# A change to a kernel

A Trainium2 kernel in raw Bass. Each change is traced through the code before it is run; then its result is given, and at the end why.

## The inputs

From the reference program:

~~~python
kernel_name = 'mk_perceiver_d1_seqx_r2_924c67'
~~~

The reference program's inputs, by name, type and shape:

~~~text
x: float32 [16, 128, 512]
ctx_1024: float32 [16, 2048, 512]
L0_xattn_wq: float32 [512, 512]
L0_xattn_bq: float32 [512]
L0_xattn_wk: float32 [512, 512]
L0_xattn_bk: float32 [512]
L0_xattn_wv: float32 [512, 512]
L0_xattn_bv: float32 [512]
L0_xattn_wo: float32 [512, 512]
L0_xattn_bo: float32 [512]
L0_attn_ln1_scale: float32 [512]
L0_attn_ln1_bias: float32 [512]
L0_attn_wq: float32 [512, 16, 32]
L0_attn_wk: float32 [512, 16, 32]
L0_attn_wv: float32 [512, 16, 32]
L0_attn_wo: float32 [16, 32, 512]
L0_attn_ln2_scale: float32 [512]
L0_attn_ln2_bias: float32 [512]
L0_attn_w1: float32 [512, 2048]
L0_attn_b1: float32 [2048]
L0_attn_w2: float32 [2048, 512]
L0_attn_b2: float32 [512]
L0_ffn_w_gate: float32 [1408, 512]
L0_ffn_w_up: float32 [1408, 512]
L0_ffn_w_down: float32 [512, 1408]
~~~

## The kernel

This version passes the check below. Parts that the changes do not touch are left out, as marked.

~~~python
import numpy as np
import concourse.bass as bass
from concourse import mybir
from contextlib import ExitStack
F32 = mybir.dt.float32
F32R = mybir.dt.float32r
ACT = mybir.ActivationFunctionType
ALU = mybir.AluOpType
AX = mybir.AxisListType
P = 128
B, S, D = 16, 128, 512
KEYS = 2048
# ... lines 13 to 20 left out
START = 1
# ... lines 22 to 73 left out
def split_matmul(pe, out, lhs, rhs, first=True, last=True):
# ... lines 75 to 225 left out
class Tile:
    def __init__(self, n, k):
        self.n, self.k = n, k
    def back(self, d):
        return Tile(self.n + (self.k - d) // UNROLL, (self.k - d) % UNROLL)
# ... lines 231 to 236 left out
def pipeline(nc, eng, step, depth, first=0):
# ... lines 238 to 244 left out
def written_out(step, depth, first=0):
# ... lines 246 to 249 left out
def drain(s):
    return s.k if isinstance(s.n, int) and s.n == B // UNROLL else None
def self_stage(nc, sc, banks, att, x, wo, bo, ln1, w_qkv, wo2, ln2, resid, y2, id_t, ones, set_up, set_before):
    stage = Stage()
# ... lines 254 to 261 left out
    causal = sc.at("s_causal", [P, S], F32, 205)
    half = sc.at("s_half", [P, 1], F32, 205.5)
    st = sc.at("s_st", [P, 3, 12], F32, 205.625)
    rstd = sc.at("s_rstd", [P, 3], F32, 205.875)
    eps_t = sc.at("s_eps", [P, 1], F32, 205.9375)
    x_t = sc.at("s_x", [P, 2, D], F32, 191)
    attT = [sc.at(f"s_attT{k}", [P, 2, D], F32R, kb) for k, kb in enumerate((187, 195))]
    yn = sc.at("s_yn", [P, D], F32, 87)
    ys = sc.at("s_ys", [P, D], F32, 89)
    xbo = [sc.at(f"s_xbo{k}", [P, D], F32, kb) for k, kb in enumerate((91, 7))]
    u = [sc.at(f"s_u{k}", [P, D], F32, kb) for k, kb in enumerate((95, 9, 11, 13))]
    x1 = [sc.at(f"s_x1_{k}", [P, D], F32, kb) for k, kb in enumerate((93, 15, 17, 19))]
    y = sc.at("s_y", [P, 2, D], F32, 1)
    am = sc.at("s_am", [P, HG, DC, S], F32, 49)
    yT = [sc.at(f"s_yT{k}", [P, D], F32R, 57 + 2 * k) for k in range(2)]
    v_t = sc.at("s_v", [P, 2, D], F32, 61)
    phi_q, relu_k = sc.at("s_phi_q", [P, D], F32, 65), sc.at("s_relu_k", [P, D], F32, 67)
    qT, kT = sc.at("s_qT", [P, D], F32, 69), sc.at("s_kT", [P, D], F32, 71)
    rden, an = sc.at("s_rden", [P, D], F32, 73), sc.at("s_an", [P, D], F32, 75)
    anT = [sc.at(f"s_anT{k}", [P, D], F32R, 77 + 2 * k) for k in range(2)]
    xm, zn, zs = (sc.at(f"s_{n}", [P, D], F32, kb) for n, kb in (("xm", 81), ("zn", 83), ("zs", 5)))
    z_out = sc.at("s_z_out", [P, 2, D], F32, 21)
    r_out = sc.at("s_r_out", [P, 2, D], F32, 25)
    bank = [banks[:, k] for k in (0, 7, 6, 2, 3, 4, 5, 1)]
    wload = [sc.sem(f"s_wload{k}") for k in range(2)]
    w_hi, w_ready, rows_loaded = sc.sem("s_w_hi"), sc.sem("s_w_ready"), sc.sem("s_rows")
    att_loaded = [sc.sem(f"s_att_loaded{k}") for k in range(2)]
    x_loaded = [sc.sem(f"s_x_loaded{k}") for k in range(2)]
    xbo_ready, m1 = sc.sem("s_xbo_ready"), sc.sem("s_m1")
    x1_ready, u_ready = sc.sem("s_x1_ready"), sc.sem("s_u_ready")
    linked = [sc.sem(f"s_linked{k}") for k in range(3)]
    var = [sc.sem(f"s_var{k}") for k in range(3)]
    rstd_ready = [sc.sem(f"s_rstd{k}") for k in range(3)]
    yn_ready, ys_ready, y_ready = sc.sem("s_yn"), sc.sem("s_ys"), sc.sem("s_y_ready")
    t2, yT_hi, yT_lo, qkv = sc.sem("s_t2"), sc.sem("s_yT_hi"), sc.sem("s_yT_lo"), sc.sem("s_qkv")
    q_ready, k_ready, v_ready = sc.sem("s_q_ready"), sc.sem("s_k_ready"), sc.sem("s_v_ready")
    t3, qT_ready, kT_ready = sc.sem("s_t3"), sc.sem("s_qT_ready"), sc.sem("s_kT_ready")
    a_done, am_ready, nd = sc.sem("s_a_done"), sc.sem("s_am_ready"), sc.sem("s_nd")
    rden_ready, an_ready, anT_hi, anT_lo = (sc.sem(f"s_{n}") for n in ("rden", "an_ready", "anT_hi", "anT_lo"))
    m3, xm_ready, r_ready, zn_ready, zs_ready, z_ready = (
        sc.sem(f"s_{n}") for n in ("m3", "xm", "r_ready", "zn", "zs", "z_ready"))
    z_stored = [sc.sem(f"s_z_stored{k}") for k in range(2)]
    r_stored = [sc.sem(f"s_r_stored{k}") for k in range(2)]
    att_v = att.rearrange("(n k) p h d -> n k p h d", k=UNROLL)
    x_v, resid_v, y2_v = (a.rearrange("(n k) s d -> n k s d", k=UNROLL) for a in (x, resid, y2))
    def load_weights(sp, n):
        if n > 1:
            sp.wait_ge(w_ready, START + 1 + DC * (n - 2))
        sp.dma_start(w_raw[n % 2][:], weights[n]).then_inc(wload[n % 2], 16)
    def load_output_bias(sp):
        sp.dma_start(rows["bo"][:], bo.to_broadcast([P, D])).then_inc(rows_loaded, 16)
    def load_first_rows(sp):
        sp.wait_ge(rows_loaded, START + 16)
        for name, src in (("s1", ln1[0]), ("b1", ln1[1])):
            sp.dma_start(rows[name][:], src.to_broadcast([P, D])).then_inc(rows_loaded, 16)
    def load_last_rows(sp):
        for name, src in (("s2", ln2[0]), ("b2", ln2[1])):
            sp.dma_start(rows[name][:], src.to_broadcast([P, D])).then_inc(rows_loaded, 16)
    def load_tile(sp, s):
        await_count(sp, m1, s.count(plus=-1))
        sp.dma_start(attT[s.ring(2)][:].bitcast(F32), att_v[s.n][s.k]).then_inc(att_loaded[s.ring(2)], 16)
        await_count(sp, xbo_ready, s.count(plus=-1))
        sp.dma_start(x_t[:, s.ring(2)], x_v[s.n][s.k]).then_inc(x_loaded[s.ring(2)], 16)
    def sync(sp, store_last):
        def step(s):
            if s.exists():
                load_tile(sp, s)
            if s.count() == LAST_AT + 1:
                store_last()
            if s.count() == B - 3:
                stage.after.load_weights(sp, 0)
                stage.after.load_weights(sp, 1)
# ... lines 334 to 340 stand in the diff
                sp.wait_ge(r_ready, START + e.count(plus=1))
                sp.dma_start(resid_v[e.n][e.k], r_out[:, e.ring(2)]).then_inc(r_stored[e.ring(2)], 16)
                sp.wait_ge(z_ready, START + e.count(plus=1))
                sp.dma_start(y2_v[e.n][e.k], z_out[:, e.ring(2)]).then_inc(z_stored[e.ring(2)], 16)
        written_out(step, 4, first=2)
    def constants(pool):
        pool.memset(eps_t[:], eps_k).then_inc(set_up, 1)
        pool.memset(half[:], -0.5).then_inc(set_up, 1)
        pool.memset(causal[:], 1.0).then_inc(set_up, 1)
        pool.wait_ge(set_up, START + set_before + 3)
        pool.affine_select(out=causal[:], in_=causal[:], compare_op=ALU.is_ge, fill=0.0, base=0,
                           pattern=[[1, S]], channel_multiplier=-1).then_inc(set_up, 1)
    def split_output_weights(pool, one):
        pool.wait_ge(wload[0], START + 16)
        pool.tensor_tensor(w_t[0][0][:], w_raw[0][:], one[:].to_broadcast([P, DC, D]), ALU.mult).then_inc(w_hi, 1)
        pool.wait_ge(w_hi, START + 1)
        pool.tensor_tensor(w_t[0][1][:], w_raw[0][:], w_t[0][0][:].bitcast(F32), ALU.subtract).then_inc(w_ready, 1)
    def rsqrt(pool, k, s):
        pool.wait_ge(var[k], START + s.count(plus=1))
        pool.tensor_tensor(rstd[:, k:k + 1], st[:, k, 10:11], half[:], ALU.pow).then_inc(rstd_ready[k], 1)
    def pool_step(pool, s, await_room=None, add_last_bias=None):
        if s.exists():
            pool.wait_ge(x_loaded[s.ring(2)], START + s.back(s.ring(2)).count(8, 16))
            if nth(s, 0):
                pool.wait_ge(rows_loaded, START + 16)
            await_count(pool, x1_ready, s.count(plus=-1))
            pool.tensor_tensor(xbo[s.ring(2)][:], x_t[:, s.ring(2)], rows["bo"][:], ALU.add).then_inc(xbo_ready, 1)
            rsqrt(pool, 0, s)
            rsqrt(pool, 1, s)
            pool.wait_ge(yn_ready, START + s.count(plus=1))
            if nth(s, 0):
                pool.wait_ge(rows_loaded, START + 48)
            pool.tensor_tensor(ys[:], yn[:], rows["s1"][:], ALU.mult).then_inc(ys_ready, 1)
            pool.wait_ge(ys_ready, START + s.count(plus=1))
            await_count(pool, t2, s.count(plus=-1))
            if await_room:
                await_room()
            pool.tensor_tensor(y[:, s.ring(2)], ys[:], rows["b1"][:], ALU.add).then_inc(y_ready, 1)
        e = s.back(3)
        if e.exists():
            pool.wait_ge(xm_ready, START + e.count(plus=1))
            await_count(pool, r_stored[e.ring(2)], e.back(e.ring(2)).count(8))
            pool.tensor_tensor(r_out[:, e.ring(2)], xm[:], x1[e.k][:], ALU.add).then_inc(r_ready, 1)
            rsqrt(pool, 2, e)
            pool.wait_ge(zn_ready, START + e.count(plus=1))
            if nth(e, 0):
                pool.wait_ge(rows_loaded, START + 80)
            pool.tensor_tensor(zs[:], zn[:], rows["s2"][:], ALU.mult).then_inc(zs_ready, 1)
            pool.wait_ge(zs_ready, START + e.count(plus=1))
            await_count(pool, z_stored[e.ring(2)], e.back(e.ring(2)).count(8))
            pool.tensor_tensor(z_out[:, e.ring(2)], zs[:], rows["b2"][:], ALU.add).then_inc(z_ready, 1)
        if add_last_bias and s.count() == LAST_AT:
            add_last_bias()
    def gpsimd(pool, add_last_bias):
        def step(s):
            if drain(s) is not None:
                for f in ((1,), (2, 3), ())[drain(s)]:
                    stage.after.weights_lo(pool, f)
            pool_step(pool, s, add_last_bias=add_last_bias)
            if s.count() == B - 1:
                stage.after.weights_lo(pool, 0)
        written_out(step, 3, first=1)
    def weights_hi(act, n, c):
        if (n, c) == (1, 0):
            act.wait_ge(w_hi, START + 1)
        act.wait_ge(wload[n % 2], START + 16 * (n // 2 + 1))
        act.activation(w_t[n][0][:, c], w_raw[n % 2][:, c], ACT.Copy).then_inc(w_hi, 1)
    def turned_hi(act, e):
        act.wait_ge(t2, START + e.count(plus=1))
        act.activation(yT[0][:], bank[1], ACT.Copy).then_inc(yT_hi, 1)
    def attention_hi(act, e):
        act.wait_ge(an_ready, START + e.count(plus=1))
        await_count(act, m3, e.count())
        act.activation(anT[0][:], an[:], ACT.Copy).then_inc(anT_hi, 1)
    def query_features(act, e):
        act.wait_ge(qkv, START + e.count(3, 1))
        act.activation(phi_q[:], bank[0], ACT.Relu).then_inc(q_ready, 1)
    def key_features(act, e):
        act.wait_ge(qkv, START + e.count(3, 2))
        act.activation(relu_k[:], bank[1], ACT.Relu).then_inc(k_ready, 1)
    def value_rows(act, e):
        act.wait_ge(qkv, START + e.count(3, 3))
# ... lines 423 to 431 left out
    def act_step(act, s):
        e1, e3 = s.back(1), s.back(3)
        if e1.exists() and not nth(e1, 0) and drain(s) is None:
# ... lines 435 to 439 left out
        if e1.exists():
            query_features(act, e1)
            if drain(s) == 0:
# ... lines 443 to 448 left out
    def scalar(act):
        def step(s):
            act_step(act, s)
            if drain(s) == 1:
# ... lines 453 to 457 left out
            if drain(s) == 2:
                act.wait_ge(stage.after.loaded, START + 32)
                stage.after.gelu(act, 0, 0)
        weights_hi(act, 4, 2)
        weights_hi(act, 4, 3)
        act_step(act, Tile(0, 1))
        written_out(step, 3, first=2)
    def stats(dve, k, src, s):
        row_stats(dve, src, st[:, k], 1e-5 if k == 0 else 1e-6, linked[k], START + s.count(STAT_LINKS), var[k])
    def normalise(dve, k, dst, src, s, done):
        dve.wait_ge(rstd_ready[k], START + s.count(plus=1))
        dve.tensor_scalar(dst, src, st[:, k, 8:9], rstd[:, k:k + 1], ALU.subtract, ALU.mult).then_inc(done, 1)
    def weights_lo(dve, n, c):
        if (n, c) == (1, 0):
            dve.wait_ge(w_ready, START + 1)
        dve.wait_ge(w_hi, START + 1 + DC * (n - 1) + c + 1)
        dve.tensor_tensor(w_t[n][1][:, c], w_raw[n % 2][:, c], w_t[n][0][:, c].bitcast(F32),
                          ALU.subtract).then_inc(w_ready, 1)
    def mask_products(dve, e):
        dve.wait_ge(a_done, START + e.count(plus=1))
        mask = causal[:].rearrange("p (g s) -> p g s", g=1).to_broadcast([P, 2 * DC, S])
        for j in range(0, HG, 2):
            dve.tensor_tensor(am[:, j:j + 2].rearrange("p j g s -> p (j g) s"),
                              banks[:, 2 + j:4 + j].rearrange("p j (g s) -> p (j g) s", g=DC), mask,
                              ALU.mult).then_inc(am_ready, 1)
    def add_input(dve, s):
        dve.wait_ge(m1, START + s.count(plus=1))
        dve.wait_ge(xbo_ready, START + s.count(plus=1))
        await_count(dve, r_ready, s.count(plus=-3))
        dve.tensor_tensor(x1[s.k][:], bank[2], xbo[s.ring(2)][:], ALU.add).then_inc(x1_ready, 1)
        dve.wait_ge(x1_ready, START + s.count(plus=1))
        stats(dve, 0, x1[s.k][:], s)
    def scale_input(dve, s):
        normalise(dve, 0, u[s.k][:], x1[s.k][:], s, u_ready)
        dve.wait_ge(u_ready, START + s.count(plus=1))
        stats(dve, 1, u[s.k][:], s)
    def normalise_input(dve, s):
        await_count(dve, ys_ready, s.count())
        normalise(dve, 1, yn[:], u[s.k][:], s, yn_ready)
    def turned_lo(dve, e):
        dve.wait_ge(yT_hi, START + e.count(plus=1))
        dve.tensor_tensor(yT[1][:], bank[1], yT[0][:].bitcast(F32), ALU.subtract).then_inc(yT_lo, 1)
    def attention_lo(dve, e):
        dve.wait_ge(anT_hi, START + e.count(plus=1))
        dve.tensor_tensor(anT[1][:], an[:], anT[0][:].bitcast(F32), ALU.subtract).then_inc(anT_lo, 1)
    def add_attention(dve, e):
        await_count(dve, zn_ready, e.count())
        await_count(dve, r_ready, e.count())
        dve.wait_ge(m3, START + e.count(plus=1))
        dve.tensor_tensor(xm[:], bank[2], u[e.k][:], ALU.add).then_inc(xm_ready, 1)
    def output_norm(dve, e):
        dve.wait_ge(xm_ready, START + e.count(plus=1))
        stats(dve, 2, xm[:], e)
        await_count(dve, zs_ready, e.count())
        normalise(dve, 2, zn[:], xm[:], e, zn_ready)
    def invert(dve, e):
        dve.wait_ge(nd, START + e.count(plus=1))
        dve.reciprocal(rden[:], bank[4]).then_inc(rden_ready, 1)
    def scale_attention(dve, e):
        dve.wait_ge(rden_ready, START + e.count(plus=1))
        await_count(dve, anT_lo, e.count())
        dve.tensor_tensor(an[:], bank[3], rden[:], ALU.mult).then_inc(an_ready, 1)
    def dve_step(dve, s):
        e1, e2, e3 = s.back(1), s.back(2), s.back(3)
        if e3.exists():
            invert(dve, e3)
        if e1.exists() and not nth(e1, 0) and drain(s) is None:
            turned_lo(dve, e1)
        if e3.exists():
            scale_attention(dve, e3)
        if s.exists():
            add_input(dve, s)
# ... lines 530 to 537 stand in the diff
        if e2.exists():
            if nth(e2, 0):
                dve.wait_ge(set_up, START + set_before + 4)
            mask_products(dve, e2)
        if drain(s) == 1:
            for j in range(MT):
                stage.after.input_lo(dve, 0, j, stage.after.first_tr[j])
        if s.exists():
            normalise_input(dve, s)
        if e3.exists():
            add_attention(dve, e3)
            if drain(s) != 1:
                output_norm(dve, e3)
        if s.count() == B - 1:
            turned_lo(dve, s)
    def vector(dve, invert_last, normalise_last):
        def step(s):
            dve_step(dve, s)
            if nth(s, 2):
                weights_lo(dve, 4, 2)
                weights_lo(dve, 4, 3)
            if LAST_AT - DC <= s.count() < LAST_AT:
                invert_last(s.count() - (LAST_AT - DC))
            if s.count() == LAST_AT:
                normalise_last()
        dve_step(dve, Tile(0, 1))
        written_out(step, 3, first=2)
    def transposes(pe, dst, src, done):
        for c in range(DC):
            mm = pe.transpose(dst[:, c * P:(c + 1) * P], src[:, c * P:(c + 1) * P], id_t[:])
        mm.then_inc(done, 1)
    def query_keys(pe, e):
        pe.wait_ge(qT_ready, START + e.count(plus=1))
        pe.wait_ge(kT_ready, START + e.count(plus=1))
        await_count(pe, an_ready, e.count())
        for g in range(DC):
            cols = slice(g * P, (g + 1) * P)
            for j in range(HG):
                rows_j = slice(j * DH, (j + 1) * DH)
                mm = pe.matmul(bank[3 + j][:, cols], kT[rows_j, cols], qT[rows_j, cols], start=True, stop=True)
        mm.then_inc(a_done, 1)
    def product(pe, dst, lhs, n, e, done):
        w = w_t[n]
        if nth(e, 0):
            pe.wait_ge(w_ready, START + 1 + DC * n)
        for c in range(DC):
            mm = split_matmul(pe, dst, [a[:, c * P:(c + 1) * P] for a in lhs], [a[:, c] for a in w],
                              c == 0, c == DC - 1)
        mm.then_inc(done, 1)
    def input_product(pe, s):
        pe.wait_ge(att_loaded[s.ring(2)], START + s.back(s.ring(2)).count(8, 16))
        await_count(pe, xm_ready, s.count(plus=-3))
        product(pe, bank[2], [attT[s.ring(2)][:, k] for k in range(2)], 0, s, m1)
    def turn_input(pe, e):
        pe.wait_ge(y_ready, START + e.count(plus=1))
        await_count(pe, k_ready, e.count())
        transposes(pe, bank[1], y[:, e.ring(2)], t2)
    def queries(pe, e):
        pe.wait_ge(yT_lo, START + e.count(plus=1))
        await_count(pe, q_ready, e.count())
        product(pe, bank[0], yT, 1, e, qkv)
    def keys(pe, e):
        product(pe, bank[1], yT, 2, e, qkv)
    def values(pe, e):
        await_count(pe, v_ready, e.count())
        product(pe, bank[7], yT, 3, e, qkv)
    def turn_features(pe, e):
        pe.wait_ge(q_ready, START + e.count(plus=1))
        await_count(pe, am_ready, e.count(2))
        transposes(pe, bank[5], phi_q[:], t3)
        pe.wait_ge(k_ready, START + e.count(plus=1))
        transposes(pe, bank[6], relu_k[:], t3)
    def output_product(pe, s, e):
        pe.wait_ge(anT_hi, START + e.count(plus=1))
        pe.wait_ge(anT_lo, START + e.count(plus=1))
        pe.wait_ge(x1_ready, START + (s.count(plus=1) if s.exists() else B))
        if not s.exists():
            await_count(pe, xm_ready, e.count())
        product(pe, bank[2], anT, 4, e, m3)
    def attend(pe, e):
        pe.wait_ge(v_ready, START + e.count(plus=1))
        pe.wait_ge(am_ready, START + e.count(2, 2))
        for g in range(DC):
            for j in range(HG):
                mm = pe.matmul(bank[3][j * DH:(j + 1) * DH, g * P:(g + 1) * P],
                               v_t[:, e.ring(2), g * P + j * DH:g * P + (j + 1) * DH], am[:, j, g],
                               start=True, stop=True)
        for j in range(HG):
            mm = pe.matmul(bank[4][j * DH:(j + 1) * DH, :], ones[:],
                           am[:, j].rearrange("p g s -> p (g s)"), start=True, stop=True)
        mm.then_inc(nd, 1)
    def tensor(pe, await_banks):
        def step(s):
            e1, e2, e3 = s.back(1), s.back(2), s.back(3)
            turn_input(pe, e1)
            input_product(pe, s)
            queries(pe, e1)
            query_keys(pe, e2)
            if e3.exists():
                output_product(pe, s, e3)
            keys(pe, e1)
            values(pe, e1)
            if s.count() == B - 1:
                turn_input(pe, s)
            attend(pe, e2)
            turn_features(pe, e1)
        def drain_first(s):
            e1, e2, e3 = s.back(1), s.back(2), s.back(3)
            queries(pe, e1)
            query_keys(pe, e2)
            output_product(pe, s, e3)
            keys(pe, e1)
            attend(pe, e2)
            values(pe, e1)
            turn_features(pe, e1)
        def drain_second(s):
            e2, e3 = s.back(2), s.back(3)
            pe.wait_ge(v_ready, START + B)
            for j in range(3):
                stage.after.turn(pe, 0, j, stage.after.first_tr[j])
            query_keys(pe, e2)
            output_product(pe, s, e3)
            pe.wait_ge(stage.after.yT_lo, START + 1)
            stage.after.turn(pe, 0, 3, stage.after.first_tr[3])
            attend(pe, e2)
            pe.wait_ge(stage.after.yT_lo, START + MT)
            stage.after.hidden(pe, 0, 0, first=True)
            stage.after.hidden(pe, 0, 1, first=True)
        queries(pe, Tile(0, 0))
        keys(pe, Tile(0, 0))
        values(pe, Tile(0, 0))
        await_banks()
        turn_features(pe, Tile(0, 0))
        for n in range(2, B):
            step(Tile(n // UNROLL, n % UNROLL))
        drain_first(Tile(B // UNROLL, 0))
        drain_second(Tile(B // UNROLL, 1))
        output_product(pe, Tile(B // UNROLL, 2), Tile(B // UNROLL, 2).back(3))
    stage.load_output_bias, stage.split_output_weights = load_output_bias, split_output_weights
    stage.load_weights, stage.load_first_rows, stage.load_last_rows, stage.load_tile = (
        load_weights, load_first_rows, load_last_rows, load_tile)
    stage.constants, stage.pool_step, stage.rows_loaded = constants, pool_step, rows_loaded
    stage.weights_hi, stage.turned_hi = weights_hi, turned_hi
    stage.weights_lo, stage.turned_lo = weights_lo, turned_lo
    stage.add_input, stage.scale_input, stage.normalise_input = add_input, scale_input, normalise_input
# ... lines 683 to 689 stand in the diff
                    q_all, shifts, attT, resid, y2, w1, b1, w2, b2, w_ff, x2, wq_ff, out):
    NS = NKC * DC
    ADDS = NS - DC
    TWINS = NS // 2
    APART = 3
    LAST = B - 1
    ALONE = 9
    WHOLE = NKC + 1
    SET_UP = 3
    PAIR = 2 * HG
    RAW_AT = 2 * DC
    KEYS_PER = 2
    def key_bank(s):
        return 4 + (s + 1) % 2
    def value_tile(s):
        return divmod((s - DC) % NS, TPC)
    with ExitStack() as stack:
        sc = Scope(nc, stack, "a")
        k_t = sc.at("x_k", [P, DC, KEYS], F32, 1)
        v_t = sc.at("x_v", [P, KT, D], F32, 33)
        raw = [sc.at(f"x_raw{n}", [P, DC, D], F32, 41 + 8 * n) for n in range(3)]
        probsT = [sc.at(f"x_probsT{k}", [P, HG, TPC, S], F32, kb) for k, kb in enumerate((65, 73, 183, 191))]
        pairs = sc.at("x_pairs", [P, HG, 2, S], F32, 81)
        total = sc.at("x_total", [P, DC, HG, S], F32, 85)
        last_sums, last_den = sc.at("x_last_sums", [P, D], F32, 29), sc.at("x_last_den", [P, D], F32, 31)
        more_pairs = sc.at("x_more_pairs", [P, HG, 2, S], F32, 101)
        shift_all = [sc.at(f"x_shift_all{g}", [P, HG, S], F32, kb) for g, kb in enumerate((93, 99, 201, 203))]
        q_max = sc.at("x_q_max", [P, DC, S], F32, 95)
        q_max_hl = [sc.at(f"x_q_max{k}", [P, DC, S], F32R, kb) for k, kb in enumerate((103, 95))]
        k_hl = [sc.at(f"x_k{k}", [P, KC], F32R, kb) for k, kb in enumerate((143, 145))]
        q_t = sc.at("x_q", [P, DC, S], F32, 97)
        acc_t = sc.at("x_acc", [P, DC, S], F32, 179)
        den_t = sc.at("x_den", [P, D], F32, 181)
        sums_out = sc.at("x_sums_out", [P, D], F32, 101)
        shift_rows = sc.at("x_shift_rows", [DH, S], F32, 106)
        out_hl = [[sc.at(f"x_out{n}_{k}", [P, D], F32R, kb) for k, kb in enumerate(kbs)]
                  for n, kbs in enumerate(((181, 101), (201, 203), (29, 31)))]
        id_t = sc.at("x_id", [P, P], F32, 105)
        shift_in = sc.at("x_shift_in", [P, P], F32, 105.5)
        shift = sc.at("x_shift", [P, S], F32R, 106)
        maxima = sc.at("x_maxima", [P, NKC, NH], F32, 106.5)
        ones = sc.at("x_ones", [P, DH], F32, 106.75)
        neg_max = sc.at("x_neg_max", [P, NH], F32, 106.875)
        ctx_t = [sc.at(f"x_ctx{k}", [P, 2, DC, KC], F32R, 107 + 16 * k) for k in range(2)]
        ctx_raw = sc.at("x_ctx_raw", [P, DC, KC], F32, 139)
        tile_raw = [sc.at(f"x_tile_raw{k}", [P, DC, P], F32, 139 + 2 * k) for k in range(2)]
        wk_t = [sc.at(f"x_wk{k}", [P, DC, D], F32R, 147 + 8 * k) for k in range(2)]
        wv_t = [sc.at(f"x_wv{k}", [P, DC, D], F32R, 163 + 8 * k) for k in range(2)]
        one = sc.at("x_one", [P, 1, 1], F32, 206)
        pick_col = sc.at("x_pick_col", [P, DC], F32, 206.125)
        pick = sc.at("x_pick", [P, DC], F32R, 206.1875)
        bk_t, bv_t = sc.at("x_bk", [P, DC], F32, 206.25), sc.at("x_bv", [P, DC], F32, 206.375)
        bank = sc.ps("bank", [P, 8, KC])
        scores, tops, proj = bank[:, 0:HG], bank[:, 4:4 + HG], bank[:, 6:8]
        loaded, w_hi, w_ready, set_up = sc.sem("x_loaded"), sc.sem("x_w_hi"), sc.sem("x_w_ready"), sc.sem("x_set_up")
        wk_loaded, wv_loaded, id_loaded = sc.sem("x_wk_loaded"), sc.sem("x_wv_loaded"), sc.sem("x_id_loaded")
        picked = sc.sem("x_picked")
        ctx_loaded, ctx_made = [sc.sem(f"x_ctx_loaded{k}") for k in range(2)], sc.sem("x_ctx_made")
        q_max_loaded, q_loaded = sc.sem("x_q_max_loaded"), sc.sem("x_q_loaded")
        k_done, k_ready = sc.sem("x_k_done"), sc.sem("x_k_ready")
        v_done, v_ready = sc.sem("x_v_done"), sc.sem("x_v_ready")
        m_done, maxed, shift_cols = sc.sem("x_m_done"), sc.sem("x_maxed"), sc.sem("x_shift_cols")
        shift_moved, shift_kept, shifted = sc.sem("x_shift_moved"), sc.sem("x_shift_kept"), sc.sem("x_shifted")
        shift_saved, shift_loaded, k_lo = sc.sem("x_shift_saved"), sc.sem("x_shift_loaded"), sc.sem("x_k_lo")
        scored, exped, pv_done = sc.sem("x_scored"), sc.sem("x_exped"), sc.sem("x_pv_done")
        paired, summed, added, den_done = sc.sem("x_paired"), sc.sem("x_summed"), sc.sem("x_added"), sc.sem("x_den_done")
        recip_ready, normed, out_made, stored = (
            sc.sem("x_recip_ready"), sc.sem("x_normed"), sc.sem("x_out_made"), sc.sem("x_stored"))
        gathered, den_out = sc.sem("x_gathered"), sc.sem("x_den_out")
        q = q_stage(nc, sc, bank, x, wq, bq, q_all, id_t, raw[2])
        late = self_stage(nc, sc, bank, attT, x, wo, bo, ln1, w_qkv, wo2, ln2, resid, y2, id_t, ones, set_up, SET_UP)
        late.after = mlp_stage(nc, sc, bank, late, y2, w1, b1, w2, b2, w_ff, resid, x2, wq_ff, id_t)
        late.after.after = ffn_stage(nc, sc, bank, late.after, q, x2, wq_ff, out, id_t)
# ... lines 763 to 804 left out
        def _(sp):
# ... lines 806 to 843 left out
            def back(i, ahead=True):
                for s in range(ALONE + 1, NS if ahead else NS - TPC):
                    load_tile(i, s)
                if ahead:
                    save_shift(i + 1, 0)
                load_q(i + 1)
                if ahead:
                    load_shift(i + 1, 0)
# ... lines 852 to 888 left out
            with looped(nc, sp, 0, LAST - 1) as i:
                back(i)
                front(i + 1, i)
            back(LAST - 1, ahead=False)
# ... lines 893 to 913 left out
        def _(pool):
# ... lines 915 to 965 left out
            def back(i, ahead=True):
                for s in range(ALONE, NS):
                    step(i, s, ahead=ahead)
# ... lines 969 to 984 left out
            with looped(nc, pool, 0, LAST - 1) as i:
                back(i)
                front(i + 1, i)
            back(LAST - 1, ahead=False)
# ... lines 989 to 996 left out
        def _(act):
# ... lines 998 to 1066 left out
            def back(i, follow=True):
                for s in range(ALONE, NS):
                    step(i, s, follow=follow)
# ... lines 1070 to 1093 left out
            with looped(nc, act, 0, LAST - 1) as i:
                back(i)
                front(i + 1, i)
            back(LAST - 1, follow=False)
# ... lines 1098 to 1120 left out
        def _(dve):
# ... lines 1122 to 1228 left out
            def back(i, follow=True):
                for s in range(ALONE, NS):
                    step(i, s, follow=follow)
# ... lines 1232 to 1255 left out
            with looped(nc, dve, 0, LAST - 1) as i:
                back(i)
                front(i + 1, i)
            back(LAST - 1, follow=False)
# ... lines 1260 to 1280 left out
        def _(pe):
# ... lines 1282 to 1421 left out
            def back(i, follow=True):
                rest(i, ALONE)
                for s in range(ALONE + 1, NS):
                    strips(i, s, follow=follow)
                    rest(i, s, follow)
# ... lines 1427 to 1464 left out
            with looped(nc, pe, 0, LAST - 1) as i:
                back(i)
                front(i + 1, i)
            back(LAST - 1, follow=False)
# ... lines 1469 to 1551 left out
    to_grid(dve, dst, mag, chain, before + 5, rounded)
    dve.wait_ge(rounded, rounded_before + 1)
    return dve.tensor_tensor(in_blocks(dst), in_blocks(dst), spread(sc4[1], nb), ALU.mult)
FC = FF // P
CHUNKS = ((0, 512), (512, 512), (1024, 384))
def mlp_stage(nc, sc, banks, before, y2, w1, b1, w2, b2, w_ff, resid, x2, wq_ff, id_t):
    wf = [[[sc.at(f"m_w{n}_{f}_{k}", [P, DC, P] if n == 1 else [P, D], F32R, kb + 4 * (n - 1) + 2 * k)
            for k in range(2)] for n in (1, 2)]
          for f, kb in enumerate((147, 131, 155, 163, 171, 179, *range(1, 81, 8)))]
    w_raw = sc.at("m_w_raw", [P, 2, 2, D], F32, 139)
    ff_src = sc.at("m_ff_src", [P, 2, QW], F32, 201)
    ff_dst = sc.at("m_ff_dst", [P, 2, QW], F32, 101)
    sc4 = [sc.at(f"m_ff_scale{k}", [P, QW // BLOCK], F32, 104 + 0.125 * k) for k in range(4)]
    ff_mag = sc.at("m_ff_mag", [P, QW], F32, 105.5)
    b1_t, b2_t = sc.at("m_b1", [P, FT], F32, 204), sc.at("m_b2", [P, D], F32, 199)
    y_t = sc.at("m_y", [P, MT, D], F32, 187)
    r_t, out_t = sc.at("m_r", [P, MT, D], F32, 81), sc.at("m_out", [P, MT, D], F32, 89)
    yT = [sc.at(f"m_yT{k}", [P, DC, MT * S], F32R, 107 + 8 * k) for k in range(2)]
    hf = sc.at("m_hf", [P, 2, MT * S], F32, 195)
    hT = [sc.at(f"m_hT{k}", [P, 2, MT * S], F32R, 123 + 4 * k) for k in range(2)]
    acc, hid, tr = ([banks[:, k] for k in ks] for ks in ((5, 2, 3, 6), (1, 4), (0, 7)))
    first_tr = [banks[:, k] for k in (0, 7, 1, 0)]
    w_loaded = [sc.sem(f"m_w_loaded{k}") for k in range(2)]
    w_hi, w_ready, loaded = sc.sem("m_w_hi"), sc.sem("m_w_ready"), sc.sem("m_loaded")
    y_loaded, r_loaded, rb_ready = sc.sem("m_y_loaded"), sc.sem("m_r_loaded"), sc.sem("m_rb_ready")
    turned, yT_hi, yT_lo = sc.sem("m_turned"), sc.sem("m_yT_hi"), sc.sem("m_yT_lo")
    hid_done, gelu_done, h_hi, h_lo = sc.sem("m_hid_done"), sc.sem("m_gelu"), sc.sem("m_h_hi"), sc.sem("m_h_lo")
    acc_done, out_ready, stored = sc.sem("m_acc_done"), sc.sem("m_out_ready"), sc.sem("m_stored")
    NM = B // MT
    y_v, r_v, x2_v = (a.rearrange("(m j) s d -> m s j d", j=MT) for a in (y2, resid, x2))
    ff_loaded, ff_stored = [[sc.sem(f"m_ff_{n}{k}") for k in range(2)] for n in ("loaded", "stored")]
    q_chain, rounded, ff_ready = sc.sem("m_q_chain"), sc.sem("m_rounded"), sc.sem("m_ff_ready")
    LATE = FT - 2 - FIRST_FF
    LAST_COLUMNS = (0, 1, 3, 4, 6, 7, 9, 10, 12)
    W_COLUMNS = {f: range((3 * f + 4) // 2, min((3 * f + 7) // 2, FT)) for f in range(1, 10)}
    FF_FROM = (0, FIRST_FF, FIRST_FF + MID_FF, FIRST_FF + 2 * MID_FF, QPIECES)
    stage = Stage()
    AHEAD = 4
    def ff_stores(m, k):
        return (FF_FROM[m] + 1 - k) // 2
    def weight_halves(f):
        return [(w_raw[:, f % 2, 0].rearrange("p (c n) -> p c n", c=DC), wf[f][0]), (w_raw[:, f % 2, 1], wf[f][1])]
    def load_weights(sp, f):
        if f == 0:
            sp.wait_ge(before.w_ready, START + 1 + 4 * DC)
        await_count(sp, w_ready, 2 * (f - 1))
        sp.dma_start(w_raw[:, f % 2, 0].rearrange("p (c n) -> p c n", c=DC), w1[f]).then_inc(w_loaded[f % 2], 16)
        sp.dma_start(w_raw[:, f % 2, 1], w2[:, f]).then_inc(w_loaded[f % 2], 16)
    def load_ff(sp, n):
        await_count(sp, ff_ready, n - 1)
        sp.dma_start(ff_src[:, n % 2], w_ff[n]).then_inc(ff_loaded[n % 2], 16)
    def store_ff(sp, n):
        sp.wait_ge(ff_ready, START + n + 1)
        sp.dma_start(wq_ff[n], ff_dst[:, n % 2]).then_inc(ff_stored[n % 2], 16)
    def load_first(sp):
        sp.wait_ge(before.m1, START + B)
        sp.wait_ge(before.xbo_ready, START + B)
        for k in range(2):
            sp.wait_ge(before.z_stored[k], START + 32)
        sp.dma_start(y_t[:], y_v[0]).then_inc(y_loaded, 16)
        sp.dma_start(b2_t[:], b2.to_broadcast([P, D])).then_inc(loaded, 16)
        sp.wait_ge(before.y_ready, START + B)
        sp.dma_start(b1_t[:], b1).then_inc(loaded, 16)
        load_ff(sp, 0)
        load_ff(sp, 1)
    def sync(sp):
        def macro(m, first=False, last=False):
            if last:
                stage.after.sync_first(sp)
            if not first:
                sp.wait_ge(out_ready, START + m * MT)
# ... lines 1623 to 1629 stand in the diff
                if first and LATE + 2 <= f < LATE + FIRST_FF:
                    load_ff(sp, f - LATE)
                if not first and not last and 2 <= f < MID_FF:
                    load_ff(sp, FF_FROM[m] + f)
                if f == (FT // 2 if first else 1) and not last:
                    sp.wait_ge(turned, START + m * MT + MT)
                    if first:
                        for k in range(2):
                            sp.wait_ge(before.r_stored[k], START + 8 * B)
                            sp.wait_ge(before.z_stored[k], START + 8 * B)
                        sp.dma_start(r_t[:], r_v[0]).then_inc(r_loaded, 16)
                    sp.dma_start(y_t[:], y_v[m + 1]).then_inc(y_loaded, 16)
                if first and LATE < f <= LATE + FIRST_FF:
                    store_ff(sp, f - 1 - LATE)
                if not first and not last and 1 <= f <= MID_FF:
                    store_ff(sp, FF_FROM[m] + f - 1)
                if last and f in LAST_COLUMNS:
                    n = FF_FROM[m] + LAST_COLUMNS.index(f)
                    store_ff(sp, n)
                    if n + 2 < QPIECES:
                        load_ff(sp, n + 2)
                if last:
                    stage.after.sync_step(sp, f)
        for m in range(NM - 1):
            macro(m, first=m == 0)
            load_ff(sp, FF_FROM[m + 1])
            load_ff(sp, FF_FROM[m + 1] + 1)
        macro(NM - 1, last=True)
        sp.wait_ge(out_ready, START + NM * MT)
        sp.dma_start(x2_v[NM - 1], out_t[:]).then_inc(stored, 16)
    def weights_lo(eng, f):
        for n, (raw, w) in enumerate(weight_halves(f)):
            eng.wait_ge(w_hi, START + 2 * f + n + 1)
            eng.tensor_tensor(w[1][:], raw, w[0][:].bitcast(F32), ALU.subtract).then_inc(w_ready, 1)
    def gpsimd(pool):
        def add_bias(m, columns):
            pool.wait_ge(r_loaded, START + m * 16 + 16)
            pool.wait_ge(gelu_done, START + m * FT + columns)
            for j in range(MT):
                pool.tensor_tensor(r_t[:, j], r_t[:, j], b2_t[:], ALU.add).then_inc(rb_ready, 1)
        pool.wait_ge(loaded, START + 32)
        with looped(nc, pool, 0, NM - 1) as m:
            add_bias(m, FT)
        add_bias(NM - 1, FT - 5)
    def weights_hi(act, f):
        act.wait_ge(w_loaded[f % 2], START + 32 * (f // 2 + 1))
        if f == 0:
            act.wait_ge(before.m1, START + B)
        if f == 1:
            act.wait_ge(before.qkv, START + 3 * B - 2)
        if f == 3:
            act.wait_ge(before.qkv, START + 3 * B - 1)
# ... lines 1682 to 1688 stand in the diff
        act.wait_ge(turned, START + m * MT + (j + 1))
        act.activation(yT[0][:, :, j * S:(j + 1) * S], src.rearrange("p (c s) -> p c s", c=DC),
                       ACT.Copy).then_inc(yT_hi, 1)
    def gelu(act, m, f):
        act.wait_ge(hid_done, START + m * FT + (f + 1))
        act.wait_ge(h_lo, START + m * FT + max(f - 1, 0))
        act.activation(hf[:, f % 2], hid[f % 2], ACT.Gelu_apprx_tanh, bias=b1_t[:, f:f + 1]).then_inc(gelu_done, 1)
        act.wait_ge(gelu_done, START + m * FT + (f + 1))
        act.activation(hT[0][:, f % 2], hf[:, f % 2], ACT.Copy).then_inc(h_hi, 1)
    def scalar(act):
        def macro(m, first=False, last=False):
            for f in range(1 if first else 0, FT):
                gelu(act, m, f)
                if first:
                    for w in W_COLUMNS.get(f, ()):
                        if w >= AHEAD:
                            weights_hi(act, w)
                if last:
                    stage.after.scalar_step(act, f)
            if not last:
                for j in range(MT):
                    input_hi(act, m + 1, j, tr[j % 2])
        macro(0, first=True)
        with looped(nc, act, 1, NM - 1) as m:
            macro(m)
        macro(NM - 1, last=True)
    def input_lo(dve, m, j, src):
        dve.wait_ge(yT_hi, START + m * MT + (j + 1))
        dve.tensor_tensor(yT[1][:, :, j * S:(j + 1) * S], src.rearrange("p (c s) -> p c s", c=DC),
                          yT[0][:, :, j * S:(j + 1) * S].bitcast(F32), ALU.subtract).then_inc(yT_lo, 1)
    def hidden_lo(dve, m, f):
        dve.wait_ge(h_hi, START + m * FT + (f + 1))
        dve.tensor_tensor(hT[1][:, f % 2], hf[:, f % 2], hT[0][:, f % 2].bitcast(F32),
                          ALU.subtract).then_inc(h_lo, 1)
    def quantise_piece(dve, n):
        dve.wait_ge(ff_loaded[n % 2], START + 16 * (n // 2 + 1))
        await_count(dve, ff_stored[n % 2], 16 * (n // 2))
        quantise(dve, ff_dst[:, n % 2], ff_src[:, n % 2], ff_mag[:], sc4, QW, q_chain,
                 START + n * QLINKS, rounded, START + n).then_inc(ff_ready, 1)
    def vector(dve):
        def macro(m, first=False, last=False):
            for f in range(FT):
                if not first or f >= 2:
                    hidden_lo(dve, m, f)
                if first:
                    for w in W_COLUMNS.get(f, ()):
                        if w >= AHEAD:
                            if w == AHEAD:
                                dve.wait_ge(w_ready, START + 2 * AHEAD)
                            weights_lo(dve, w)
                if first and LATE <= f < LATE + FIRST_FF:
                    quantise_piece(dve, f - LATE)
                if not first and not last and f < MID_FF:
                    quantise_piece(dve, FF_FROM[m] + f)
                if last and f in LAST_COLUMNS:
                    quantise_piece(dve, FF_FROM[m] + LAST_COLUMNS.index(f))
                if last:
                    stage.after.vector_step(dve, f)
            if not last:
                for j in range(MT):
                    input_lo(dve, m + 1, j, tr[j % 2])
            dve.wait_ge(rb_ready, START + m * MT + MT)
            dve.wait_ge(stored, START + m * 16)
            for j in range(MT):
                dve.wait_ge(acc_done, START + m * MT + (j + 1))
                dve.tensor_tensor(out_t[:, j], acc[j], r_t[:, j], ALU.add).then_inc(out_ready, 1)
        for m in range(NM):
            macro(m, first=m == 0, last=m == NM - 1)
    def turn(pe, m, j, dst):
        pe.wait_ge(y_loaded, START + m * 16 + 16)
        for c in range(DC):
            mm = pe.transpose(dst[:, c * P:(c + 1) * P], y_t[:, j, c * P:(c + 1) * P], id_t[:])
        mm.then_inc(turned, 1)
    def hidden(pe, m, f, first=False):
# ... lines 1763 to 1768 left out
    def output(pe, m, f, first=False):
# ... lines 1770 to 1772 left out
        for j in range(MT):
            if first and f == 0 and j == MT - 1:
                pe.wait_ge(before.xm_ready, START + B)
# ... lines 1776 to 1783 left out
        def macro(m, first=False, last=False):
# ... lines 1785 to 1800 left out
        macro(0, first=True)
# ... lines 1802 to 1804 left out
    stage.load_weights, stage.load_first, stage.sync = load_weights, load_first, sync
    stage.weights_lo, stage.gpsimd = weights_lo, gpsimd
    stage.weights_hi, stage.input_hi, stage.gelu, stage.scalar = weights_hi, input_hi, gelu, scalar
    stage.input_lo, stage.hidden_lo, stage.vector = input_lo, hidden_lo, vector
    stage.turn, stage.hidden, stage.tensor = turn, hidden, tensor
    stage.first_tr, stage.yT_lo, stage.loaded = first_tr, yT_lo, loaded
    stage.turned, stage.ff_stored, stage.ff_stores, stage.gelu_done = turned, ff_stored, ff_stores, gelu_done
    stage.rb_ready, stage.acc_done, stage.out_ready, stage.stored = rb_ready, acc_done, out_ready, stored
    return stage
def ffn_stage(nc, sc, banks, before, q, x2, wq_ff, out, id_t):
# ... lines 1815 to 1882 left out
        first = (k * FF + t) * D
# ... lines 1884 to 1891 left out
        first = 2 * FF * D + r * P * FF
# ... lines 1893 to 1920 left out
    def sync(sp):
        def step(s):
            if s.exists() and not (isinstance(s.n, int) and s.n == 0):
                load_x(sp, s)
            e = s.back(3)
# ... lines 1926 to 1934 left out
    def gpsimd(pool):
# ... lines 1936 to 1942 left out
        def step(s):
            e1 = s.back(1)
# ... lines 1945 to 1985 left out
    def scalar(act):
        def step(s):
            e1, e2 = s.back(1), s.back(2)
# ... lines 1989 to 2011 left out
        pipeline(nc, act, step, 2, first=1)
# ... lines 2013 to 2049 left out
    def vector(dve):
# ... lines 2051 to 2059 left out
        def step(s):
            e1, e2, e3 = (s.back(d) for d in (1, 2, 3))
# ... lines 2062 to 2069 left out
            if e3.exists():
                dve.wait_ge(down, O0 + e3.count(plus=1))
                await_from(dve, stored[e3.ring(2)], S0, e3.back(e3.ring(2)).count(8))
# ... lines 2073 to 2110 left out
        pipeline(nc, dve, step, 3, first=1)
# ... lines 2112 to 2136 left out
    def tensor(pe):
        def step(s):
            e1, e2 = s.back(1), s.back(2)
# ... lines 2140 to 2177 left out
        pipeline(nc, pe, step, 2, first=1)
# ... lines 2179 to 2232 left out
~~~

## The check

Each version is built for the chip and then run in the instruction-level simulator with its race detector on. The run must end, and the outputs must be finite and agree with the reference within bounds. A version can fail by a data race, a semaphore race, a deadlock, NaN or inf, wrong values, a read of memory that it has not written, or a refusal by the build. The simulator fills memory that was never written with NaN and refuses most reads of bytes that still belong to an earlier tile.

## Change 1, to the kernel above

~~~diff
--- before.py
+++ after.py
@@ -334,7 +334,7 @@
             if drain(s) == 0:
                 stage.after.load_first(sp)
             elif drain(s) is not None:
-                for f in ((2,), (3, 4), ())[drain(s) - 1]:
+                for f in ((2,), (3, 4), (5, 6))[drain(s) - 1]:
                     stage.after.load_weights(sp, f)
             e = s.back(4)
             if e.exists():
@@ -530,8 +530,8 @@
         if e3.exists():
             attention_lo(dve, e3)
         if drain(s) == 2:
+            output_norm(dve, s.back(4))
             stage.after.hidden_lo(dve, 0, 0)
-            output_norm(dve, s.back(4))
             stage.after.hidden_lo(dve, 0, 1)
         if s.exists():
             scale_input(dve, s)
@@ -683,7 +683,7 @@
     stage.input_product, stage.turn_input, stage.x1_ready = input_product, turn_input, x1_ready
     stage.sync, stage.gpsimd, stage.scalar, stage.vector, stage.tensor = sync, gpsimd, scalar, vector, tensor
     stage.w_ready, stage.m1, stage.xbo_ready, stage.y_ready = w_ready, m1, xbo_ready, y_ready
-    stage.qkv, stage.r_ready, stage.xm_ready = qkv, r_ready, xm_ready
+    stage.qkv, stage.z_ready, stage.xm_ready = qkv, z_ready, xm_ready
     stage.r_stored, stage.z_stored = r_stored, z_stored
     return stage
 def attention_phase(nc, x, wq, bq, ctx, wk, bk, wv, bv, ident, wo, bo, ln1, w_qkv, wo2, ln2,
@@ -1623,7 +1623,7 @@
                 sp.dma_start(r_t[:], r_v[m]).then_inc(r_loaded, 16)
                 sp.dma_start(x2_v[m - 1], out_t[:]).then_inc(stored, 16)
             for f in range(FT):
-                if first:
+                if first and f > 1:
                     for w in W_COLUMNS.get(f, ()):
                         if w + 2 < FT:
                             load_weights(sp, w + 2)
@@ -1682,7 +1682,7 @@
         if f == 4:
             act.wait_ge(before.qkv, START + 3 * B)
         if f == 6:
-            act.wait_ge(before.r_ready, START + B)
+            act.wait_ge(before.z_ready, START + B)
         for raw, w in weight_halves(f):
             act.activation(w[0][:], raw, ACT.Copy).then_inc(w_hi, 1)
     def input_hi(act, m, j, src):
~~~

### Trace

1. The diff by hunk.
 - `sync` of the self stage: drain 3 now calls `load_weights` for 5 and 6 (`w_raw`, `w_loaded`, `w_ready`).
 - `dve_step`, drain 2: `output_norm` of `s.back(4)` moves ahead of `hidden_lo(0,0)`.
 - Exports: `r_ready` out, `z_ready` in.
 - `sync` of the MLP: weight loads at f = 1 are dropped.
 - `weights_hi`, f == 6: waits `before.z_ready` instead of `before.r_ready`.

2. Are any columns lost or loaded twice? `W_COLUMNS` gives 1: 3,4; 2: 5; 3: 6,7; 4: 8; 5: 9,10. At f = 1 the old loop loaded w + 2 = 5,6, and f = 0 has no entry. The new drain 3 loads exactly 5,6, and f = 2 continues with 7. `[drain(s) - 1]` is 2 at drain 3, so the index is legal. Each column is loaded once, in the same order.

3. Is `w_raw` overwritten early? `await_count(sp, w_ready, 2 * (f - 1))` gives 8 for column 5 and 10 for column 6. Pool makes the low halves of 0..3. DVE waits `2 * AHEAD` = 8 before column 4, so 10 means column 4 is done. Each low half waits for its own `w_hi`, so both readers have finished. `w_loaded` thresholds, 96 for column 5 and 128 for column 6, keep one load pair in flight per slot.

4. Can SP now hang? Load 6 precedes the stores of tile 15 and needs column 4 low, made by DVE in MLP f = 1 after `output_norm(15)`. That norm needs Pool's `rsqrt(2, 15)`, behind `r_out(15)`, which awaits `r_stored[1]` at 8*14 = 112: tiles 1..13. Tile 13 is stored at SP drain 1. `z_out(14)` needs tile 12, stored at drain 0. ACT's high half of 4 follows `gelu(0,1)`, needing `hid_done` 2 from `drain_second`. None of these printed waits needs the store of tile 15. No cycle.

5. Does the moved norm hang DVE? It needs `rstd_ready[2]` for tile 14, from Pool drain 1, behind `weights_lo` of 2 and 3. Load 3 waits for `w_ready` 4 and load 4 for 6, both met by Pool. The ACT calls for high halves 2 and 3 stand in left-out lines, but the printed drain 2 has only `gelu`, and the macro skips w < 4, so they precede `gelu(0,0)`. aside, they do not need `hidden_lo(0,0)`, whose result ACT first awaits in `gelu` at f = 2. Norm 14 still precedes norm 15 on `st[:, 2]`. Closed.

6. Which protection did the old position of loads 5 and 6 give? SP had waited for `z_ready` 16, so `w_loaded` carried that order to ACT. Column 6 occupies 1..9 KiB: high halves at 1 and 5, low at 3 and 7. `zs` is at 5, read by `z_out(15)`. The new ACT wait is `z_ready` START + 16, raised by that very instruction. `y` at 1..5 was finished by the transposes before the MLP products; `xbo[1]` at 7 was read by `add_input(15)` on DVE. Closed.

7. Column 5 at 179..187 loses the indirect order too. Its high half follows `gelu(0,2)`, needing `hid_done` 3. PE issues that product after the last `output_product`, and the Trainium skill's TensorE page states that matmuls complete in program order. Every self-stage weight read is therefore over, wherever the left-out layout puts it.

8. Columns 7 to 9: `u[3]` at 13, `x1[3]` at 19, `z_out` at 21..25, `r_out` at 25..29. Loads 7, 8 and 9 still follow SP's waits for `r_ready` and `z_ready` 16 and the stores of tile 15. For the stores' reads, the Trainium skill's DMA page guarantees earlier reads finished only within one queue of one engine. That dependence and the position of loads 8 and 9 behind the stores are unchanged.

9. Does `z_ready` reach B, and is the name bound? `pool_step` drains e = 13, 14, 15, giving 16 increments; `z_ready` is a local of `self_stage`. The only printed user of `before.r_ready` was the replaced line. Left-out users cannot be checked.

10. The loads move, and the wait they used to imply is now written out. The riskiest access is ACT's write over `zs`, closed by `act.wait_ge(before.z_ready, START + B)`. No fault follows from the printed lines; the forecast is a pass.

Verdict before the run: it passes the check (chance of passing: 87 in 100).

### Result

The version passed the check. It also gave the right result on a Trainium2 chip.

## Why change 1 passed

A near version failed with a data race:

~~~text
RaceCondition: Single-core race (core 0)
WRITE(m_w2_6_0_196) without proper synchronization with prior op READ(s_zs_167) which is Pool instruction #1379, but this WRITE is only synchronized with Pool instructions through #1377.
Prior Instruction I-2325 :  PL TensorTensor wait:S[a_s_z_stored1]>=113 out=[dt.float32@s_z_out_168_set+512:[[1024, 128], [1, 512]]] in=[dt.float32@s_zs_167_set:[[512, 128], [1, 512]], dt.float32@s_b2_131_set:[[512, 128], [1, 512]]] op=AluOpType.add  update:S[a_s_z_ready]++1
[cut]
~~~

From that version to this one:

~~~diff
--- before.py
+++ after.py
@@ -531,6 +531,6 @@
             attention_lo(dve, e3)
         if drain(s) == 2:
+            output_norm(dve, s.back(4))
             stage.after.hidden_lo(dve, 0, 0)
-            output_norm(dve, s.back(4))
             stage.after.hidden_lo(dve, 0, 1)
         if s.exists():
@@ -684,5 +684,5 @@
     stage.sync, stage.gpsimd, stage.scalar, stage.vector, stage.tensor = sync, gpsimd, scalar, vector, tensor
     stage.w_ready, stage.m1, stage.xbo_ready, stage.y_ready = w_ready, m1, xbo_ready, y_ready
-    stage.qkv, stage.r_ready, stage.xm_ready = qkv, r_ready, xm_ready
+    stage.qkv, stage.z_ready, stage.xm_ready = qkv, z_ready, xm_ready
     stage.r_stored, stage.z_stored = r_stored, z_stored
     return stage
@@ -1683,5 +1683,5 @@
             act.wait_ge(before.qkv, START + 3 * B)
         if f == 6:
-            act.wait_ge(before.r_ready, START + B)
+            act.wait_ge(before.z_ready, START + B)
         for raw, w in weight_halves(f):
             act.activation(w[0][:], raw, ACT.Copy).then_inc(w_hi, 1)
~~~

The weak point is the loss of an indirect order. Before the change, loads 5 and 6 stood behind SP's tile-15 waits on `z_ready`, so `w_loaded` carried that order to ACT. Now they are issued at drain 3, ahead of those waits. Column 6 starts at 1 KiB, so its second high half `m_w2_6_0` lies at 5 KiB, where `zs` lies.

The near version has the same early loads but ends the f == 6 guard with `before.r_ready`. Pool raises `r_ready` on `r_out`, before it computes `zs` and then reads it for `z_out`. Its message names exactly this pair: WRITE(m_w2_6_0_196) against READ(s_zs_167) by Pool #1379, the `s_z_out` add that updates `a_s_z_ready`. ACT was ordered only through #1377.

In this version `act.wait_ge(before.z_ready, START + B)` waits for the sixteenth increment, and that last increment is raised by the reading instruction itself. The rule comes from the message and the code: after a compute read, a writer on another engine must wait, directly or through other engines' waits, on an increment raised by the last instruction that reads the bytes or by a later compute instruction or drain of its engine. The Trainium skill's PSUM page states that engine-attached updates fire on completion.

The moved `output_norm` adds no wait on `hidden_lo` and does not touch this pair.

The trace in hindsight. The forecast was right. Step 6 decided it: it placed column 6 over `zs` and matched the wait to the `z_out` instruction; the near version's message names the same pair. Recounted: columns 5 and 6 load once; `w_ready` offsets 8 and 10; `w_loaded` offsets 96 and 128; `r_stored[1]` offset 112, that is seven stores, tiles 1 to 13; `z_ready` 16.

Step 5 (where high halves 2 and 3 stand, and who first awaits the low hidden half), step 7 (where PE issues the third hidden product and what shares column 5's bytes) and step 9 (other users of `before.r_ready`) rested partly on left-out lines. The pass shows that no fault came from these in the simulator; the separate chip run gave the right result too.

To carry over. When loads are issued earlier so that a store-side wait no longer stands before them, check each overlaid buffer for its last read, and, where that is a compute read, check that the replacement wait uses, directly or through other engines' waits, a semaphore raised by that reading instruction or by a later compute instruction or drain on the same engine, not only by an earlier one.
